# A change to a kernel

A Trainium2 kernel in Tile. Each change is traced through the code before it is run; then its result is given, and at the end why.

## The inputs

The reference program's inputs, by name, type and shape:

~~~text
L0_attn_x: float32 [4, 2048, 256]
L0_attn_weight_qkv: float32 [256, 768]
L0_attn_out_w: float32 [256, 256]
L0_attn_out_b: float32 [256]
L0_ffn_W_r: float32 [256, 256]
L0_ffn_W_k: float32 [256, 256]
L0_ffn_W_v: float32 [256, 256]
L0_ffn_mu_r: float32 [256]
L0_ffn_mu_k: float32 [256]
~~~

## The kernel

This version passes the check below.

~~~python
import concourse.bass as bass
import concourse.tile as tile
from concourse import mybir
from concourse.masks import make_identity
F32 = mybir.dt.float32
F32R = mybir.dt.float32r
F16 = mybir.dt.float16
I32 = mybir.dt.int32
AF = mybir.ActivationFunctionType
ALU = mybir.AluOpType
AX = mybir.AxisListType
B, N, D = 4, 2048, 256
P = 128
CH = 512
NCH = N // CH
QB = 256
NBLK = N // QB
NG = B * NBLK
KT = N // P
EPS = 1e-5
PSC = 32768.0
XA = 8
XB = 6
def build(tc, x, wqT, wkT, wvT, owT, out_b, w_rT, w_kT, w_vT, mu_r, mu_k, out):
    nc = tc.nc
    cp = tc.alloc_tile_pool(name="cp", bufs=1)
    pool = tc.alloc_tile_pool(name="mp", bufs=1)
    ps_s = tc.alloc_tile_pool(name="ps_s", bufs=2, space=bass.MemoryType.PSUM)
    ps_z = tc.alloc_tile_pool(name="ps_z", bufs=1, space=bass.MemoryType.PSUM)
    ps_m = tc.alloc_tile_pool(name="ps_m", bufs=2, space=bass.MemoryType.PSUM)
    def new(shape, dt, tag, name, bufs):
        return pool.tile(shape, dt, tag=tag, name=name, bufs=bufs)
    def new_m(name, shape=(P, 2, QB)):
        return ps_m.tile(list(shape), F32, tag="m", name=name)
    ident = cp.tile([P, P], F32, name="ident")
    nhalf = cp.tile([P, P], F32, name="nhalf")
    bias_bc = cp.tile([P, D], F32, name="bias_bc")
    mu_rs = cp.tile([P, 2], F32, name="mu_rs")
    mu_ks = cp.tile([P, 2], F32, name="mu_ks")
    GH = cp.tile([P, 2, D], F16, name="GH")
    GL = cp.tile([P, 2, D], F16, name="GL")
    esc = cp.tile([P, 1], F32, name="esc")
    nesc = cp.tile([P, 1], F32, name="nesc")
    ones = cp.tile([1, P], F32, name="ones")
    sm = cp.tile([P, 8], F32, name="sm")
    def pair_r(name):
        return cp.tile([P, 2, D], F32R, name=name + "H"), cp.tile([P, 2, D], F32R, name=name + "L")
    Wvo, Wr, Wk, Wv = (pair_r(n) for n in ("Wvo", "Wr", "Wk", "Wv"))
    def mm_group(out_ap, pairs):
        for i, (l, r) in enumerate(pairs):
            nc.tensor.matmul(out_ap, l, r, start=(i == 0), stop=(i == len(pairs) - 1))
    def three(a, b):
        return ((a[0], b[0]), (a[0], b[1]), (a[1], b[0]))
    X, XT, TT, PTs, DEN, Z, CARRY, AS, E = {}, {}, {}, {}, {}, {}, {}, {}, {}
    def rows(t, g, n):
        b, q = divmod(g, N // n)
        return t[b, q * n:(q + 1) * n, :].rearrange("(j p) d -> p j d", p=P)
    def stats(src, name):
        n = src.shape[1]
        st = new([P, n, 6], F32, f"st{n}", "st" + name, 2)
        mv = new([P, n, 2], F32, f"mv{n}", "mv" + name, 6)
        for j in range(n):
            nc.vector.bn_stats(st[:, j, :], src[:, j, :])
        for j in range(n):
            nc.vector.bn_aggr(mv[:, j, :], st[:, j, :])
        ve = new([P, 2, n], F32, f"ve{n}", "ve" + name, 6)
        nc.vector.tensor_scalar(ve[:, 0, :], mv[:, :, 1], EPS, None, ALU.add)
        nc.vector.tensor_scalar(ve[:, 1, :], mv[:, :, 0], -1.0, None, ALU.mult)
        rs = new([P, n], F32, f"rs{n}", "rs" + name, 6)
        nc.gpsimd.tensor_tensor(rs, ve[:, 0, :], nhalf[:, 0:n], ALU.pow)
        nm = new([P, n], F32, f"nm{n}", "nm" + name, 6)
        nc.gpsimd.tensor_tensor(nm, ve[:, 1, :], rs, ALU.mult)
        return nm, rs
    def eng(e):
        return {"dve": nc.vector, "pool": nc.gpsimd}[e]
    def norm(e, dst, src, nm, rs, j):
        if e == "act":
            nc.scalar.activation(dst, src, AF.Identity, bias=nm[:, j:j + 1], scale=rs[:, j:j + 1])
        else:
            eng(e).tensor_scalar(dst, src, rs[:, j:j + 1], nm[:, j:j + 1], ALU.mult, ALU.add)
    def half(T, g, tag):
        if g % 2 == 0:
            T[g // 2] = new([P, 4, 3, P], F16, tag, f"{tag}{g // 2}", 8)
        return T[g // 2][:, 2 * (g % 2):2 * (g % 2) + 2]
    def a_load(g):
        AS[g] = {"x": new([P, 2, D], F32, "xa", f"xa{g}", XA)}
        nc.sync.dma_start(out=AS[g]["x"], in_=rows(x, g, QB))
    def a_stats(g):
        AS[g]["st"] = stats(AS[g]["x"], f"a{g}")
    def a_norm(g, e1="pool", e2="pool"):
        S = AS[g]
        nm, rs = S["st"]
        S["X"] = half(X, g, "X")
        for j in range(2):
            norm(e1, S["X"][:, j, 0:2, :].rearrange("p a d -> p (a d)"), S["x"][:, j, :], nm, rs, j)
        for j in range(2):
            xh = S["x"][:, j, P:D]
            norm(e2, xh, xh, nm, rs, j)
    def a_split(g, e="dve"):
        Xh = AS[g]["X"]
        eng(e).tensor_tensor(Xh[:, :, 2, :], AS[g]["x"][:, :, P:D], Xh[:, :, 1, :], ALU.subtract)
    def a_tr(g):
        nc.sync.dma_start_transpose(out=half(XT, g, "XT").rearrange("p j a t -> p (j a) t"),
                                    in_=AS.pop(g)["X"].rearrange("p j a d -> p (j a d)"))
    def t_mm(g):
        js = slice(2 * (g % 2), 2 * (g % 2) + 2)
        xl, xhH, xhL = (XT[g // 2][:, js, a, :] for a in range(3))
        ps = new_m(f"tps{g}")
        for m in range(2):
            ms = slice(m * P, (m + 1) * P)
            mm_group(ps[:, m, :], [(GH[:, 0, ms], xl), (GL[:, 0, ms], xl), (GH[:, 1, ms], xhH),
                                   (GL[:, 1, ms], xhH), (GH[:, 1, ms], xhL)])
        TT[g] = ps
    def t_hi(g):
        tH = new([P, 2, QB], F16, "tH", f"tH{g}", 2)
        nc.scalar.copy(tH, TT[g])
        TT[g] = (TT[g], tH)
    def t_lo(g):
        ps, tH = TT[g]
        tL = new([P, 2, QB], F16, "tL", f"tL{g}", 2)
        nc.vector.tensor_tensor(tL, ps, tH, ALU.subtract)
        TT[g] = (tH, tL)
    def s_mm(g, i, h, s):
        tH, tL = TT[g]
        qs = slice(i * P, (i + 1) * P)
        for k in range(2):
            xl, xhH, xhL = (XT[(g // NBLK) * NCH + 2 * h + k][:, :, a, :] for a in range(3))
            mm_group(s[:, k, :], [(tH[:, 0, qs], xl), (tL[:, 0, qs], xl), (tH[:, 1, qs], xhH),
                                  (tL[:, 1, qs], xhH), (tH[:, 1, qs], xhL)])
    def pv(g, kts):
        if kts[0] == 0:
            Z[g] = ps_z.tile([P, 2, 512], F32, tag="z", name=f"z{g}")
        z, PT = Z[g], PTs[g]
        z0, z1 = z[:, 0, 0:QB], z[:, 1, 0:QB]
        for kt in kts:
            xl, xhH, xhL = (X[(g // NBLK) * NCH + kt // 4][:, kt % 4, a, :] for a in range(3))
            pH, pL = PT[:, kt // 8, kt % 8, :], PT[:, kt // 8, 8 + kt % 8, :]
            first, last = kt == 0, kt == KT - 1
            nc.tensor.matmul(z0, xl, pH, start=first, stop=False)
            nc.tensor.matmul(z0, xl, pL, start=False, stop=last)
            nc.tensor.matmul(z1, xhH, pH, start=first, stop=False)
            nc.tensor.matmul(z1, xhH, pL, start=False, stop=False)
            nc.tensor.matmul(z1, xhL, pH, start=False, stop=last)
    def hl_pair(name):
        return new([P, 2, QB], F32R, "H", "H" + name, 3), new([P, 2, QB], F32R, "L", "L" + name, 3)
    def tok_mm(ps, A, W):
        for j in range(2):
            ts = slice(j * P, (j + 1) * P)
            mm_group(ps[:, j, :], [(a[:, c, ts], w[:, c, :]) for c in range(2) for a, w in three(A, W)])
    class Block:
        def __init__(self, g):
            self.g = g
            self.q = g % NBLK
        def t(self, tag, bufs=2, dt=F32):
            return new([P, 2, QB], dt, tag, f"{tag}{self.g}_", bufs)
        def load(self):
            self.x = self.t("x", XB)
            nc.sync.dma_start(out=self.x, in_=rows(x, self.g, QB))
        def zout(self):
            z = Z[self.g][:, :, 0:QB]
            H, L = Z[self.g] = hl_pair(f"z{self.g}")
            nc.scalar.copy(H, z)
            nc.vector.tensor_tensor(L, z, H.bitcast(F32), ALU.subtract)
        def proj(self):
            self.ps = new_m(f"op{self.g}")
            tok_mm(self.ps, Z.pop(self.g), Wvo)
        def y_ln2(self):
            g = self.g
            dn = DEN[g]
            ds = new([P, 2], F32, "ds", f"ds{g}", 2)
            nc.vector.tensor_tensor(ds, dn[:, :, 0], dn[:, :, 1], ALU.add)
            nc.vector.tensor_scalar(ds, ds, PSC, None, ALU.mult)
            rd = new([P, 2], F32, "rd", f"rd{g}", 2)
            nc.vector.reciprocal(rd, ds)
            self.y = self.t("y")
            for j in range(2):
                nc.vector.scalar_tensor_tensor(self.y[:, j, :], self.ps[:, j, :], rd[:, j:j + 1], bias_bc,
                                               ALU.mult, ALU.add)
            self.st = stats(self.y, f"b{g}")
        def x1(self):
            nm, rs = self.st
            for j in range(2):
                norm("act", self.y[:, j, :], self.y[:, j, :], nm, rs, j)
            nc.gpsimd.tensor_tensor(self.x, self.x, self.y, ALU.add)
        def ln3(self):
            self.st = stats(self.x, f"c{self.g}")
        def h_norm(self):
            nm, rs = self.st
            self.h = self.t("h")
            for j in range(2):
                norm("act", self.h[:, j, :], self.x[:, j, :], nm, rs, j)
        def h_tr(self):
            self.ps = new_m(f"ht{self.g}")
            for c in range(2):
                for j in range(2):
                    nc.tensor.transpose(self.ps[:, c, j * P:(j + 1) * P], self.h[:, j, c * P:(c + 1) * P], ident)
        def h_out(self):
            g = self.g
            self.hT = hT = new([P, 2, QB + 1], F32, "hT", f"hT{g}", 2)
            if self.q == 0:
                nc.gpsimd.memset(hT[:, :, 0:1], 0.0)
            else:
                nc.gpsimd.tensor_copy(hT[:, :, 0:1], E[g - 1].hT[:, :, QB:QB + 1])
            nc.scalar.copy(hT[:, :, 1:QB + 1], self.ps)
            self.dd = self.t("dd", 1)
            nc.gpsimd.tensor_tensor(self.dd, hT[:, :, 1:QB + 1], hT[:, :, 0:QB], ALU.subtract)
        def mix(self, nm, mu):
            m = self.t("m" + nm, 1)
            for c in range(2):
                nc.vector.scalar_tensor_tensor(m[:, c, :], self.dd[:, c, :], mu[:, c:c + 1],
                                               self.hT[:, c, 0:QB], ALU.mult, ALU.add)
            return m
        def mixes(self):
            self.mk, self.mr = self.mix("k", mu_ks), self.mix("r", mu_rs)
        def split(self, nm, m):
            H, L = hl_pair(f"{nm}{self.g}")
            nc.scalar.copy(H, m)
            nc.gpsimd.tensor_tensor(L, m, H.bitcast(F32), ALU.subtract)
            return H, L
        def splits(self):
            self.k, self.r = self.split("k", self.mk), self.split("r", self.mr)
        def k_mm(self):
            self.ps = new_m(f"k{self.g}")
            for m in range(2):
                ms = slice(m * P, (m + 1) * P)
                mm_group(self.ps[:, m, :], [(w[:, c, ms], a[:, c, :]) for c in range(2) for w, a in three(Wk, self.k)])
        def k_act(self):
            self.ka = ka = self.t("ka", 1)
            self.kas = hl_pair(f"ka{self.g}")
            nc.scalar.activation(ka, self.ps, AF.Relu)
            nc.vector.scalar_tensor_tensor(ka, self.ps, 0.0, ka, ALU.max, ALU.mult)
            nc.scalar.copy(self.kas[0], ka)
        def k_lo(self):
            H, L = self.kas
            nc.vector.tensor_tensor(L, self.ka, H.bitcast(F32), ALU.subtract)
        def r_mm(self):
            self.ps = new_m(f"r{self.g}")
            tok_mm(self.ps, self.r, Wr)
        def r_act(self):
            self.th = self.t("th", 1)
            nc.scalar.activation(self.th, self.ps, AF.Tanh, scale=0.5)
        def o_mm(self):
            self.ps = new_m(f"o{self.g}")
            tok_mm(self.ps, self.kas, Wv)
        def y4(self):
            self.y = self.t("y4")
            nc.vector.scalar_tensor_tensor(self.y, self.th, 1.0, self.ps, ALU.add, ALU.mult)
        def ln4(self):
            self.st = stats(self.y, f"d{self.g}")
        def fin(self):
            nm, rs = self.st
            for j in range(2):
                norm("act", self.y[:, j, :], self.y[:, j, :], nm, rs, j)
            nc.gpsimd.tensor_tensor(self.x, self.x, self.y, ALU.add)
        def store(self):
            nc.sync.dma_start(out=rows(out, self.g, QB), in_=self.x)
    srcs = {"wq": wqT, "wk": wkT, "wv": wvT, "ow": owT, "w_k": w_kT, "w_r": w_rT, "w_v": w_vT}
    tags = {"wq": ("mk", 1), "wk": ("mr", 1), "wv": ("h", 2), "ow": ("y", 2), "w_k": ("ka", 1), "w_r": ("th", 1),
            "w_v": ("y4", 2), "w16": ("x", XB), "wvo": ("dd", 1)}
    W = {}
    def scratch(k):
        tag, bufs = tags[k]
        W[k] = new([P, 2, D], F32, tag, "scr_" + k, bufs)
    def w_load(eng_q, *ks):
        for k in ks:
            scratch(k)
            eng_q.dma_start(out=W[k], in_=srcs[k].rearrange("(c p) d -> p c d", p=P))
    def low(k, n, copy):
        w16 = W["w16"].rearrange("p c d -> p (c d)").bitcast(F16).rearrange("p (a c d) -> p a c d", a=4, c=2)[:, n]
        copy(w16, W[k][:, :, 0:P])
        copy(W[k][:, :, 0:P], w16)
    def outer(ps, a, b):
        for c in range(2):
            mm_group(ps[:, c, :], [(a[:, e, c * P:(c + 1) * P], b[:, e, :]) for e in range(2)])
    def split_w(src, pair):
        nc.scalar.copy(pair[0], src)
        nc.vector.tensor_tensor(pair[1], src, pair[0].bitcast(F32), ALU.subtract)
    def g_scale(gps):
        gm, gb, p2, rp = (sm[:, i:i + 1] for i in range(4))
        gmx = sm[0:1, 4:5]
        nc.vector.tensor_reduce(gm, gps, AX.XY, ALU.max, apply_absolute_value=True)
        mt = new_m("mt", (1, P))
        nc.tensor.transpose(mt, gm, ident)
        yield
        nc.vector.tensor_reduce(gmx, mt, AX.X, ALU.max)
        gbp = new_m("gbp", (P, 1))
        nc.tensor.matmul(gbp, ones, gmx, start=True, stop=True)
        yield
        nc.vector.tensor_scalar(gb, gbp, 2.0 ** -100, None, ALU.max)
        nc.vector.tensor_scalar(p2.bitcast(I32), gb.bitcast(I32), 0x7F800000, None, ALU.bitwise_and)
        nc.vector.reciprocal(rp, p2)
        nc.vector.tensor_scalar(rp, rp, 64.0, None, ALU.mult)
        nc.scalar.activation(GH, gps, AF.Copy, scale=rp)
        yield
        nc.vector.scalar_tensor_tensor(GL, gps, rp, GH, ALU.mult, ALU.subtract)
        nc.vector.tensor_scalar(esc, p2, 1.0 / 1024.0, None, ALU.mult)
        nc.vector.tensor_scalar(nesc, p2, -1.0 / 1024.0, None, ALU.mult)
        yield
    def head():
        nc.gpsimd.memset(nhalf, -0.5)
        nc.scalar.activation(ones, nhalf[0:1, :], AF.Copy, scale=-2.0)
        make_identity(nc, ident)
        scratch("w16")
        w_load(nc.sync, "wq")
        w_load(nc.scalar, "wk")
        for g in range(NBLK):
            a_load(g)
        low("wq", 0, nc.scalar.copy)
        low("wk", 1, nc.scalar.copy)
        gps = new_m("gps")
        outer(gps, W["wq"], W["wk"])
        gs = g_scale(gps)
        def n1(g):
            a_norm(g, "act", "pool" if g in POOLED else "dve")
        def n2(g):
            a_split(g, "pool" if g in POOLED else "dve")
            a_tr(g)
        POOLED = (2, 4, 6)
        a_stats(0)
        a_stats(1)
        n1(0)
        a_stats(2)
        n2(0)
        n1(1)
        next(gs)
        n2(1)
        a_stats(3)
        n1(2)
        n2(2)
        next(gs)
        a_stats(4)
        n1(3)
        next(gs)
        n2(3)
        a_stats(5)
        n1(4)
        next(gs)
        t_mm(0)
        n2(4)
        a_stats(6)
        n1(5)
        t_hi(0)
        n2(5)
        a_stats(7)
        t_lo(0)
        n1(6)
        n2(6)
        n1(7)
        n2(7)
        w_load(nc.sync, "wv", "ow", "w_k", "w_r", "w_v")
        nc.sync.dma_start(out=bias_bc, in_=out_b.partition_broadcast(P))
        nc.sync.dma_start(out=mu_ks, in_=mu_k.rearrange("(c p) -> p c", p=P))
        nc.sync.dma_start(out=mu_rs, in_=mu_r.rearrange("(c p) -> p c", p=P))
        low("wv", 2, nc.scalar.copy)
        a_load(NBLK)
    def rest_1():
        scratch("wvo")
        nc.scalar.copy(W["wvo"], W["vps"])
        split_w(W["wvo"], Wvo)
    def rest_2():
        split_w(W["w_k"], Wk)
        split_w(W["w_r"], Wr)
    def rest_3():
        nc.vector.tensor_scalar(W["w_v"], W["w_v"], 0.5, None, ALU.mult)
        split_w(W["w_v"], Wv)
    def hooks(it, i):
        e0, e1, e2, e3 = (E.get(it - d) for d in (2, 3, 4, 5))
        w1, pa, ms, w3, pb, end = [], [], [], [], [], []
        def on(e, lst, *names):
            if e is not None:
                lst += [getattr(e, n) for n in names]
        if i == 0:
            on(e0, w1, "zout")
            on(e3, w1, "y4")
            on(e1, w1, "h_norm")
            on(e0, pa, "proj")
            on(e1, pa, "h_tr")
            on(e1, ms, "h_out")
            on(e0, w3, "y_ln2")
            on(e3, w3, "ln4")
            on(e2, pb, "k_mm")
        else:
            on(e2, w1, "k_act")
            on(e0, w1, "x1")
            on(e3, w1, "fin")
            on(e2, pa, "r_mm")
            on(e2, ms, "r_act")
            on(e2, w3, "k_lo")
            on(e1, w3, "mixes")
            on(e0, w3, "ln3")
            on(e2, pb, "o_mm")
            on(e1, end, "splits")
            on(e3, end, "store")
            on(E.get(it - 1), end, "load")
            if 1 <= it < NG - 1:
                pa.insert(0, lambda: t_mm(it + 1))
                ms.insert(0, lambda: t_hi(it + 1))
                w3.insert(0, lambda: t_lo(it + 1))
        if it == 1:
            pb.append(rest_2 if i else rest_1)
        elif it == 2 and i == 0:
            pb.append(rest_3)
        b, q = divmod(it, NBLK)
        s = 2 * q + i
        for j in range(NBLK):
            g = (b + 1) * NBLK + j
            s0 = 2 * j if j < NBLK - 1 else 2 * j - 1
            for gg, s1 in ((g, s0), (g + NBLK, s0 + 2 * NBLK)):
                if NBLK <= gg < NG:
                    k = s - s1
                    if k == -1:
                        end.append(lambda g=gg: a_load(g))
                    elif k == 0:
                        w3.append(lambda g=gg: a_stats(g))
                    elif k == 1:
                        w1.append(lambda g=gg: a_norm(g))
                        w3.append(lambda g=gg: a_split(g))
                        end.append(lambda g=gg: a_tr(g))
        return w1, pa, ms, w3, pb, end
    def run(fs):
        for f in fs:
            f()
    class Scores:
        def __init__(self, g, i):
            self.g, self.i, self.n = g, i, f"{g}_{i}"
            if i == 0:
                E[g] = Block(g)
                PTs[g] = new([P, 2, KT, QB], F16, "PT", f"PT{g}", 2)
                DEN[g] = new([P, 2, 2], F32, "den", f"den{g}", 3)
            self.mx = new([P, 2], F32, "mx", f"mx{self.n}", 3)
            self.s, self.p, self.hl = [None] * 2, [None] * 2, [None] * 2
        def mm(self, h, pl=ps_s, tag="s"):
            self.s[h] = pl.tile([P, 2, 512], F32, tag=tag, name=f"s{self.n}_{h}")
            s_mm(self.g, self.i, h, self.s[h])
        def max(self, h):
            nc.vector.tensor_reduce(self.mx[:, h:h + 1], self.s[h], AX.XY, ALU.max)
        def bias(self):
            self.bb = new([P, 1], F32, "bb", f"bb{self.n}", 3)
            nc.vector.tensor_scalar(self.bb, self.mx[:, 0:1], self.mx[:, 1:2], nesc, ALU.max, ALU.mult)
        def exp(self, h):
            self.p[h] = new([P, 1024], F32, "p", f"p{self.n}_{h}", 3)
            nc.scalar.activation(self.p[h], self.s[h].rearrange("p a q -> p (a q)"), AF.Exp, bias=self.bb, scale=esc,
                                 accum_out=DEN[self.g][:, self.i, h:h + 1])
        def hi(self, h):
            self.hl[h] = new([P, 2, 1024], F16, "hl", f"hl{self.n}_{h}", 3)
            nc.scalar.activation(self.hl[h][:, 0, :], self.p[h], AF.Copy, scale=PSC)
        def lo(self, h):
            hl = self.hl[h]
            nc.vector.scalar_tensor_tensor(hl[:, 1, :], self.p[h], PSC, hl[:, 0, :], ALU.mult, ALU.subtract)
            nc.sync.dma_start_transpose(out=PTs[self.g][:, h, :, self.i * P:(self.i + 1) * P],
                                        in_=hl.rearrange("p a k -> p (a k)"))
    def first():
        s0, s1 = Scores(0, 0), Scores(0, 1)
        h0, h1 = hooks(0, 0), hooks(0, 1)
        s0.mm(0)
        s0.mm(1)
        t_mm(1)
        s1.mm(0, ps_z, "z")
        W["vps"] = new_m("vps")
        outer(W["vps"], W["wv"], W["ow"])
        s1.mm(1)
        s0.max(0)
        s0.max(1)
        s0.bias()
        s1.max(0)
        for h in range(2):
            s0.exp(h)
            s0.hi(h)
        t_hi(1)
        s0.lo(0)
        s1.max(1)
        s1.bias()
        s0.lo(1)
        t_lo(1)
        for h in range(2):
            s1.exp(h)
            s1.hi(h)
            s1.lo(h)
        for fs in h0 + h1:
            run(fs)
    def step(it, i):
        w1, pa, ms, w3, pb, end = hooks(it, i)
        run(w1)
        if it < NG:
            sc = Scores(it, i)
            for h in range(2):
                sc.mm(h)
                sc.max(h)
            sc.bias()
            for h in range(2):
                sc.exp(h)
        run(pa)
        if 1 <= it <= NG:
            pv(it - 1, range(8 * i, 8 * i + 8))
        run(ms)
        run(w3)
        run(pb)
        if it < NG:
            for h in range(2):
                sc.hi(h)
                sc.lo(h)
        run(end)
    with tc.manual_schedule():
        head()
        first()
        for it in range(1, NG + 6):
            for i in range(2):
                step(it, i)
    for pl in (ps_m, ps_z, ps_s, pool, cp):
        pl.release()
def kernel(**inputs):
    import numpy as np
    import concourse.bacc as _bacc
    from concourse.bass_utils import run_bass_kernel_spmd as _run
    a = {k[3:]: np.asarray(v) for k, v in inputs.items()}
    S = D // 4
    def roll(v, ax):
        return np.roll(v, S, axis=ax)
    def cc(v):
        return np.ascontiguousarray(v)
    wT = roll(a["attn_weight_qkv"].T, 1)
    arrays = {
        "x": cc(roll(a["attn_x"], 2)),
        "wqT": cc(wT[0:D]), "wkT": cc(wT[D:2 * D]), "wvT": cc(wT[2 * D:3 * D]),
        "owT": cc(roll(a["attn_out_w"].T, 1)),
        "out_b": cc(roll(a["attn_out_b"], 0)),
        "w_rT": cc(roll(roll(a["ffn_W_r"].T, 0), 1)),
        "w_kT": cc(roll(roll(a["ffn_W_k"].T, 0), 1)),
        "w_vT": cc(roll(roll(a["ffn_W_v"].T, 0), 1)),
        "mu_r": cc(roll(a["ffn_mu_r"], 0)),
        "mu_k": cc(roll(a["ffn_mu_k"], 0)),
    }
    nc = _bacc.Bacc("TRN2", target_bir_lowering=False, num_devices=1)
    ins = {}
    feed = {}
    for k, v in arrays.items():
        ins[k] = nc.dram_tensor(f"in_{k}_dram", v.shape, mybir.dt.from_np(v.dtype), kind="ExternalInput").ap()
        feed[f"in_{k}_dram"] = v
    out = nc.dram_tensor("out_0_dram", (B, N, D), F32, kind="ExternalOutput").ap()
    with tile.TileContext(nc) as tc:
        build(tc, out=out, **ins)
    r = _run(nc, [feed], core_ids=[0])
    return np.ascontiguousarray(np.roll(r.results[0]["out_0_dram"], -S, axis=2))
~~~

## The check

Each version is built for the chip and then run in the instruction-level simulator with its race detector on. The run must end, and the outputs must be finite and agree with the reference within bounds. A version can fail by a data race, a semaphore race, a deadlock, NaN or inf, wrong values, a read of memory that it has not written, or a refusal by the build. The simulator fills memory that was never written with NaN and refuses most reads of bytes that still belong to an earlier tile. Tile gives a tile its slot at its first write; tiles of one tag take their slots in the order in which the code first writes them, while other ready work may be reordered; a deadlock over slots is found when the kernel is built.

## Change 1, to the kernel above

~~~diff
--- before.py
+++ after.py
@@ -20,7 +20,7 @@
 EPS = 1e-5
 PSC = 32768.0
 XA = 8
-XB = 6
+XB = 7
 def build(tc, x, wqT, wkT, wvT, owT, out_b, w_rT, w_kT, w_vT, mu_r, mu_k, out):
     nc = tc.nc
     cp = tc.alloc_tile_pool(name="cp", bufs=1)
@@ -127,20 +127,18 @@
             xl, xhH, xhL = (XT[(g // NBLK) * NCH + 2 * h + k][:, :, a, :] for a in range(3))
             mm_group(s[:, k, :], [(tH[:, 0, qs], xl), (tL[:, 0, qs], xl), (tH[:, 1, qs], xhH),
                                   (tL[:, 1, qs], xhH), (tH[:, 1, qs], xhL)])
-    def pv(g, kts):
-        if kts[0] == 0:
+    def pv(g, kts, cs=(0, 1)):
+        if g not in Z:
             Z[g] = ps_z.tile([P, 2, 512], F32, tag="z", name=f"z{g}")
         z, PT = Z[g], PTs[g]
-        z0, z1 = z[:, 0, 0:QB], z[:, 1, 0:QB]
         for kt in kts:
             xl, xhH, xhL = (X[(g // NBLK) * NCH + kt // 4][:, kt % 4, a, :] for a in range(3))
             pH, pL = PT[:, kt // 8, kt % 8, :], PT[:, kt // 8, 8 + kt % 8, :]
-            first, last = kt == 0, kt == KT - 1
-            nc.tensor.matmul(z0, xl, pH, start=first, stop=False)
-            nc.tensor.matmul(z0, xl, pL, start=False, stop=last)
-            nc.tensor.matmul(z1, xhH, pH, start=first, stop=False)
-            nc.tensor.matmul(z1, xhH, pL, start=False, stop=False)
-            nc.tensor.matmul(z1, xhL, pH, start=False, stop=last)
+            for c in cs:
+                prs = ((xhH, pH), (xhH, pL), (xhL, pH)) if c else ((xl, pH), (xl, pL))
+                for n, (a, p) in enumerate(prs):
+                    nc.tensor.matmul(z[:, c, 0:QB], a, p, start=(kt == 0 and n == 0),
+                                     stop=(kt == KT - 1 and n == len(prs) - 1))
     def hl_pair(name):
         return new([P, 2, QB], F32R, "H", "H" + name, 3), new([P, 2, QB], F32R, "L", "L" + name, 3)
     def tok_mm(ps, A, W):
@@ -156,14 +154,15 @@
         def load(self):
             self.x = self.t("x", XB)
             nc.sync.dma_start(out=self.x, in_=rows(x, self.g, QB))
-        def zout(self):
-            z = Z[self.g][:, :, 0:QB]
-            H, L = Z[self.g] = hl_pair(f"z{self.g}")
-            nc.scalar.copy(H, z)
-            nc.vector.tensor_tensor(L, z, H.bitcast(F32), ALU.subtract)
+        def zout(self, cs=slice(0, 2)):
+            if cs.start == 0:
+                self.z = hl_pair(f"z{self.g}")
+            (H, L), z = self.z, Z[self.g][:, cs, 0:QB]
+            nc.scalar.copy(H[:, cs, :], z)
+            nc.vector.tensor_tensor(L[:, cs, :], z, H[:, cs, :].bitcast(F32), ALU.subtract)
         def proj(self):
             self.ps = new_m(f"op{self.g}")
-            tok_mm(self.ps, Z.pop(self.g), Wvo)
+            tok_mm(self.ps, self.z, Wvo)
         def y_ln2(self):
             g = self.g
             dn = DEN[g]
@@ -177,24 +176,24 @@
                 nc.vector.scalar_tensor_tensor(self.y[:, j, :], self.ps[:, j, :], rd[:, j:j + 1], bias_bc,
                                                ALU.mult, ALU.add)
             self.st = stats(self.y, f"b{g}")
-        def x1(self):
+        def x1(self, ns=("act", "act"), e="pool"):
             nm, rs = self.st
             for j in range(2):
-                norm("act", self.y[:, j, :], self.y[:, j, :], nm, rs, j)
-            nc.gpsimd.tensor_tensor(self.x, self.x, self.y, ALU.add)
+                norm(ns[j], self.y[:, j, :], self.y[:, j, :], nm, rs, j)
+            eng(e).tensor_tensor(self.x, self.x, self.y, ALU.add)
         def ln3(self):
             self.st = stats(self.x, f"c{self.g}")
-        def h_norm(self):
+        def h_norm(self, ns=("act", "act")):
             nm, rs = self.st
             self.h = self.t("h")
             for j in range(2):
-                norm("act", self.h[:, j, :], self.x[:, j, :], nm, rs, j)
+                norm(ns[j], self.h[:, j, :], self.x[:, j, :], nm, rs, j)
         def h_tr(self):
             self.ps = new_m(f"ht{self.g}")
             for c in range(2):
                 for j in range(2):
                     nc.tensor.transpose(self.ps[:, c, j * P:(j + 1) * P], self.h[:, j, c * P:(c + 1) * P], ident)
-        def h_out(self):
+        def h_out(self, e="pool"):
             g = self.g
             self.hT = hT = new([P, 2, QB + 1], F32, "hT", f"hT{g}", 2)
             if self.q == 0:
@@ -203,19 +202,23 @@
                 nc.gpsimd.tensor_copy(hT[:, :, 0:1], E[g - 1].hT[:, :, QB:QB + 1])
             nc.scalar.copy(hT[:, :, 1:QB + 1], self.ps)
             self.dd = self.t("dd", 1)
-            nc.gpsimd.tensor_tensor(self.dd, hT[:, :, 1:QB + 1], hT[:, :, 0:QB], ALU.subtract)
+            eng(e).tensor_tensor(self.dd, hT[:, :, 1:QB + 1], hT[:, :, 0:QB], ALU.subtract)
         def mix(self, nm, mu):
             m = self.t("m" + nm, 1)
             for c in range(2):
                 nc.vector.scalar_tensor_tensor(m[:, c, :], self.dd[:, c, :], mu[:, c:c + 1],
                                                self.hT[:, c, 0:QB], ALU.mult, ALU.add)
             return m
+        def k_mix(self):
+            self.k = self.split("k", self.mix("k", mu_ks), "dve")
+        def r_mix(self):
+            self.r = self.split("r", self.mix("r", mu_rs), "pool")
         def mixes(self):
             self.mk, self.mr = self.mix("k", mu_ks), self.mix("r", mu_rs)
-        def split(self, nm, m):
+        def split(self, nm, m, e="pool"):
             H, L = hl_pair(f"{nm}{self.g}")
             nc.scalar.copy(H, m)
-            nc.gpsimd.tensor_tensor(L, m, H.bitcast(F32), ALU.subtract)
+            eng(e).tensor_tensor(L, m, H.bitcast(F32), ALU.subtract)
             return H, L
         def splits(self):
             self.k, self.r = self.split("k", self.mk), self.split("r", self.mr)
@@ -247,11 +250,8 @@
             nc.vector.scalar_tensor_tensor(self.y, self.th, 1.0, self.ps, ALU.add, ALU.mult)
         def ln4(self):
             self.st = stats(self.y, f"d{self.g}")
-        def fin(self):
-            nm, rs = self.st
-            for j in range(2):
-                norm("act", self.y[:, j, :], self.y[:, j, :], nm, rs, j)
-            nc.gpsimd.tensor_tensor(self.x, self.x, self.y, ALU.add)
+        def fin(self, **kw):
+            self.x1(**kw)
         def store(self):
             nc.sync.dma_start(out=rows(out, self.g, QB), in_=self.x)
     srcs = {"wq": wqT, "wk": wkT, "wv": wvT, "ow": owT, "w_k": w_kT, "w_r": w_rT, "w_v": w_vT}
@@ -391,7 +391,7 @@
             on(e2, pb, "o_mm")
             on(e1, end, "splits")
             on(e3, end, "store")
-            on(E.get(it - 1), end, "load")
+            on(E.get(it), end, "load")
             if 1 <= it < NG - 1:
                 pa.insert(0, lambda: t_mm(it + 1))
                 ms.insert(0, lambda: t_hi(it + 1))
@@ -405,7 +405,7 @@
         for j in range(NBLK):
             g = (b + 1) * NBLK + j
             s0 = 2 * j if j < NBLK - 1 else 2 * j - 1
-            for gg, s1 in ((g, s0), (g + NBLK, s0 + 2 * NBLK)):
+            for gg, s1 in ((g, s0 + (g == NBLK)), (g + NBLK, s0 + 2 * NBLK)):
                 if NBLK <= gg < NG:
                     k = s - s1
                     if k == -1:
@@ -480,6 +480,7 @@
             run(fs)
     def step(it, i):
         w1, pa, ms, w3, pb, end = hooks(it, i)
+        last = (it, i) == (NG - 1, 1)
         run(w1)
         if it < NG:
             sc = Scores(it, i)
@@ -489,23 +490,103 @@
             sc.bias()
             for h in range(2):
                 sc.exp(h)
+                if last:
+                    sc.hi(h)
+                    sc.lo(h)
         run(pa)
         if 1 <= it <= NG:
             pv(it - 1, range(8 * i, 8 * i + 8))
         run(ms)
         run(w3)
         run(pb)
-        if it < NG:
+        if not last:
             for h in range(2):
                 sc.hi(h)
                 sc.lo(h)
         run(end)
+    def tail():
+        e27, e28, e29, e30, e31 = (E[g] for g in range(NG - 5, NG))
+        mid, lo, hi = ("dve", "act"), slice(0, 1), slice(1, 2)
+        g = NG - 1
+        e30.zout()
+        e30.proj()
+        e30.y_ln2()
+        e29.h_norm()
+        e29.h_tr()
+        e29.h_out()
+        e28.k_mm()
+        e28.k_act()
+        e28.r_mm()
+        e28.r_act()
+        e28.k_lo()
+        e27.y4()
+        e30.x1(e="dve")
+        e30.ln3()
+        e27.ln4()
+        pv(g, range(KT), (0,))
+        e29.mixes()
+        e29.splits()
+        e28.o_mm()
+        e27.fin()
+        e27.store()
+        e31.zout(lo)
+        e30.h_norm(mid)
+        e30.h_tr()
+        pv(g, range(KT), (1,))
+        e28.y4()
+        e30.h_out("dve")
+        e28.ln4()
+        e30.k_mix()
+        e30.r_mix()
+        e28.fin()
+        e28.store()
+        e31.zout(hi)
+        e31.proj()
+        e31.y_ln2()
+        e29.k_mm()
+        e29.k_act()
+        e29.r_mm()
+        e29.r_act()
+        e31.x1(mid, "dve")
+        e31.ln3()
+        e29.k_lo()
+        e29.o_mm()
+        e30.k_mm()
+        e31.h_norm(mid)
+        e31.h_tr()
+        e30.k_act()
+        e31.h_out("dve")
+        e31.k_mix()
+        e30.r_mm()
+        e30.r_act()
+        e30.k_lo()
+        e31.r_mix()
+        e31.k_mm()
+        e30.o_mm()
+        e29.y4()
+        e31.k_act()
+        e31.k_lo()
+        e29.ln4()
+        e31.r_mm()
+        e31.r_act()
+        e31.o_mm()
+        e30.y4()
+        e30.ln4()
+        e31.y4()
+        e31.ln4()
+        e29.fin()
+        e29.store()
+        e30.fin(ns=mid)
+        e30.store()
+        e31.fin(ns=mid, e="dve")
+        e31.store()
     with tc.manual_schedule():
         head()
         first()
-        for it in range(1, NG + 6):
+        for it in range(1, NG):
             for i in range(2):
                 step(it, i)
+        tail()
     for pl in (ps_m, ps_z, ps_s, pool, cp):
         pl.release()
 def kernel(**inputs):
~~~

### Trace

1. The diff in order.
 - `XB` goes 6→7: tag `x` gains a slot.
 - `pv` gains `cs` and creates z when `g not in Z`. z is `[P,2,512]`, so two PSUM banks.
 - `zout` can run per half and keeps `self.z`; `proj` reads it.
 - `x1`, `h_norm`, `h_out`, `split` and `fin` take engine choices.
 - `k_mix` and `r_mix` are new: tags `mk`, `mr`, `H`, `L`.
 - `load` uses `E.get(it)`.
 - The slot of block 8 moves by `(g == NBLK)`.
 - `step` gets a `last` branch, and the loop stops at `NG`.
 - `tail()` replaces steps 32 to 37. It touches `m` (2 bufs), `H`/`L` (3), `th`, `dd`, `mk`, `mr`, `ka` (1), `hT`, `y`, `h`, `y4` (2).

2. Space. The big tags per partition:
 - X and XT 49152, xa 16384, tH/tL 4096, H/L 12288, x 14336.
 - y, h, hT, y4, dd, mk, mr, ka and th about 26700.
 - PT 32768, p and hl 24576, constants about 21100, small tiles about 1500.
 - The sum is near 203000 bytes against about 212,800, about 10 KB free. PSUM: s 4 banks, z 2, m 2, which is 8 as before.

3. `load`. `Scores(it, 0)` creates `E[it]` before `hooks(it, 1)` is called, and `first()` builds s0 and s1 before its hooks. Blocks 0 to 31 are each loaded once, at the end of step (it,1), after the store of it-5. Five blocks are live against 7 slots. Block 31 is loaded before `tail`, so `e31.x1` has its data.

4. Block 8. At b=0, j=0, `s1` is 1.
 - s=0 gives k=-1, so `a_load(8)` runs a second time after the one in `head`. It makes a second `xa8` tile in another `xa` slot and overwrites `AS[8]`.
 - The first copy is a DMA write that nobody reads. `a_stats(8)` runs in h1, after h0's `end`, and reads the second copy.
 - `a_norm(8)` at s=2 precedes `a_norm(9)` at s=3, so `half` has its tile.
 - The two tiles share a name; no printed line shows whether names must differ, so nothing rests on that.

5. `pv` with `cs`. For c=0, start holds at kt=0, n=0 and stop at kt=15, n=1. For c=1, stop is at n=2. The halves lie in banks 0 and 1. The Trainium skill's PSUM page says a `first_mm` clears bits only in the bank it writes, so c=1 cannot clear c=0's bits. `e31.zout(lo)` reads bank 0 while `pv(g, range(KT), (1,))` writes bank 1. No collision there.

6. State on entering `tail`, after step (31,1):
 - 30 has its z in PSUM, 29 has done `ln3`, 28 has done `splits`, 27 has done `o_mm`, 26 is stored.
 - Held: `m` by o27; `H`/`L` by k28 and r28; `th` by th27.

7. Does `e28.r_act()` before `e27.y4()` lock `th` (1 slot)? th28 on ACT waits for y4(27) on DVE. The DVE work ahead of y4(27) is y_ln2(30), the k28 product and k_lo(28), and none needs th28. A write may wait for a release that the code writes later on another engine: `first()` already has `s1.mm(1)` (third `s` tile, 2 slots) ahead of `s0.exp`. No cycle.

8. Does `m` lock, with o27 held until y4(27)? The other slot serves op30, ht29, k28 and r28 in turn, each freed by y_ln2, h_out, k_act and r_act on other engines. Slots come from a free pool, so none has to wait for o27. Later, o29 is held while k30, ht31 and r30 pass through the other slot. r_act(30) waits for y4(29) over `th`; the DVE work before y4(29) needs only H copies that ACT issues before r_act(30). That holds too.

9. `H` and `L`, 3 slots each, in code order:
 - z30 enters: live k28, r28, z30. `proj` frees z30 and `k_mm`(28) frees k28.
 - ka28 enters; `r_mm`(28) frees r28. Live: ka28.
 - `e29.splits()` adds k29 and r29: live ka28, k29, r29. `e28.o_mm()` frees ka28.
 - `e31.zout(lo)` adds z31: live k29, r29, z31. All three slots are held.
 - `e30.k_mix()` calls `hl_pair`, and `nc.scalar.copy(H, m)` is the first write of a fourth tile.

10. Who frees a slot for Hk30?
 - z31 is freed by `e31.proj()`, k29 by `e29.k_mm()`, r29 by `e29.r_mm()`. All are PE work, in that order, after `e30.k_mix()`.
 - `e31.proj()` reads both halves of z31 (`for c in range(2)`), so it needs `e31.zout(hi)`. That is an ACT copy into H and a DVE subtract into L.
 - The ACT copy stands behind Hk30's ACT copy; the DVE subtract stands behind k30's DVE subtract, which reads Hk30.

11. Can PE go around it? `e29.k_mm()` has its operands ready (k29 was split long before), but it is behind `e31.proj()` on PE. Its `m` tile also comes after op31 in tag order. So in written order: ACT Hk30 copy → a slot → PE proj31 (k_mm29 queued behind it) → ACT zout(hi) copy → behind the Hk30 copy. The cycle closes.

12. zout(hi) is not a first write, so a scheduler that let it pass the blocked copy on ACT, and k30's subtract on DVE, would escape. The code is inside `tc.manual_schedule()`, whose body is not printed; its name and the hand-laid order point to each engine keeping its written order. Step 7 needed only waits across engines, not a swap within one. The old loop never held more than three: z is freed by `proj` and k by `k_mm` before ka, and ka by `o_mm` before `splits`.

13. Remaining places.
 - `e30.h_out("dve")`: dd29 was freed by `e29.mixes()`, and hT30 takes hT28's slot.
 - `x1` and `h_out` with DVE use SBUF fp32 operands, which are legal.
 - The `last` branch of `step` issues `hi`/`lo` right after each `exp`, within 3 slots of `p` and `hl`. `tail`'s pv reads PT31 after those transposes.
 - `Z` is no longer popped; its keys are unique per block.

14. Weighing. Values, banks and space hold. The one fault found is the fourth `H`/`L` tile at `e30.k_mix()`, with k29, r29 and z31 all held and every release behind `e31.zout(hi)`. If each engine keeps its written order, this is certain and would be found when slots are assigned. It stays open in so far as the scheduler may leave the written order, for one by moving zout(hi) ahead on both ACT and DVE. The forecast is a deadlock over slots.

Verdict before the run: it deadlocks (chance of passing: 30 in 100).

### Result

The version deadlocked.

~~~text
DeadlockException: Deadlock detected!
Tile Hk30_11001 (needed by I-11003, InstTensorCopy from kernel.py::220) is waiting for a slot of tag 'H' of pool 'mp' (bufs=3); all of that tag's slots are held by Hk29_10893, Hr29_10897, Hz31_10918.
If the tiles on a line above must be live at the same time, raise bufs= for their tag or give some of them another tag.
  line 621, in kernel: with tile.TileContext(nc) as tc:
~~~

## Trying a fix

Steps 9 to 12 found it: `Hk30_11001` is the fourth tile, and `Hk29_10893`, `Hr29_10897`, `Hz31_10918` hold all three `H` slots. The patch puts `e30`'s mixes after their releases. The same slip: `e31.y4()` needs a third `y4` slot, but `e31.ln4()` precedes `e29.fin()` on Pool.

~~~diff
--- before.py
+++ after.py
@@ -537,6 +537,4 @@
         e30.h_out("dve")
         e28.ln4()
-        e30.k_mix()
-        e30.r_mix()
         e28.fin()
         e28.store()
@@ -548,4 +546,6 @@
         e29.r_mm()
         e29.r_act()
+        e30.k_mix()
+        e30.r_mix()
         e31.x1(mid, "dve")
         e31.ln3()
@@ -573,8 +573,8 @@
         e30.y4()
         e30.ln4()
+        e29.fin()
+        e29.store()
         e31.y4()
         e31.ln4()
-        e29.fin()
-        e29.store()
         e30.fin(ns=mid)
         e30.store()
~~~

At the moved mixes z31, k29 and r29 have been released, so ka29, k30 and r30 fill three slots; later counts also stay at three. y4(31) now follows block 29's release. No space is added. The remaining risk is th30: `e30.r_act()` still precedes `e29.y4()`, but DVE reaches that read without ACT work behind it. The `m` tiles o29 and o30 pass likewise. Chance of passing: 85 in 100.

The patched version passed the check.

The run confirms that the patched order passes; it was not run on a chip. The patch cures the fault for the check, with no slot added. It gives up starting block 30's mixes before `e31.proj()`; five slots in `hl_pair` would be another mend for `H` and `L`, costing 8192 bytes, but the `y4` order would still need its own mend. Nothing tested the `y4` hunk alone, so its cycle, though it follows from the code, is not proven by a run.

## Why change 1 failed

The deciding rule is that a tile waits until a slot of its tag is free, and that inside `tc.manual_schedule()`, where each engine keeps its written order, no engine may have to pass the waiting first write to bring about the release. The message states the wait itself. Before the change, `proj` and `k_mm` had released their tiles before `ka` came, and `o_mm` had released `ka` before `splits`, so three slots were enough.

The second rule is the same for `y4`, with hidden helper work. The third tile, `e31.y4()`, needs y4(29) freed by the Pool add in `e29.fin()`. In the failing version that add is written after `e31.ln4()`, whose Pool `pow` needs y4(31). This cycle is read from the code; no run showed it. In the old loop `fin` of a block came one half-step after its `y4` and before the next block's, so one `y4` tile was live at a time.

On a chip. The build stops while the instructions are being ordered, so no program exists and nothing reaches a chip.

The trace in hindsight. The forecast was right, by the real cause. Steps 9 to 11 decided it, and they hold.

Step 12 rested on the unprinted body of `tc.manual_schedule()`; the result settles that the build did not escape by moving `e31.zout(hi)` ahead.

The trace missed the `y4` cycle. Step 13 passed over it, and step 14 speaks of "The one fault found". The patched version does not have it, since `e29.fin()` now precedes `e31.y4()`. The doubled load of block 8 in step 4 stands untouched and did no harm in the passing run.

Step 7 leaves the subtract of `e30.zout()` out of the DVE work ahead of y4(27). Step 8 says that the DVE work before y4(29) needs only H copies from ACT, but it also needs, for one, the `hT` copy in `e31.h_out("dve")`. ACT issues what that DVE work needs before the `r_act` in question, so both conclusions stand.

To carry over. When a hand-ordered loop is unrolled into an interleaved tail, count for each tag the tiles live at every first write. Where they fill the slots, check that at least one of them can be released without any engine first having to get past that write or past work that depends on it, including hidden helper work such as the Pool `pow` in `stats`. A release that is written later on another engine is no fault by itself.
